# A change to a kernel

A Trainium2 kernel in Tile for eight cores. Each change is traced through the code before it is run; then its result is given, and at the end why.

## The inputs

The reference program's inputs, by name, type and shape, before any split over the cores:

~~~text
x: bfloat16 [4, 32, 32, 16]
L0_conv_M: bfloat16 [32, 32, 1, 32, 32, 1]
L0_conv_Wp: bfloat16 [32, 32, 1, 32, 32, 1]
L0_conv_G: bfloat16 [32, 32, 3, 3, 16, 16]
L1_conv_M: bfloat16 [32, 32, 1, 32, 32, 1]
L1_conv_Wp: bfloat16 [32, 32, 1, 32, 32, 1]
L1_conv_G: bfloat16 [32, 32, 3, 3, 16, 16]
L2_conv_M: bfloat16 [32, 32, 1, 32, 32, 1]
L2_conv_Wp: bfloat16 [32, 32, 1, 32, 32, 1]
L2_conv_G: bfloat16 [32, 32, 3, 3, 16, 16]
L3_conv_h0: bfloat16 [16, 16, 1, 1]
L3_conv_numerators: bfloat16 [4, 16, 16, 8, 8]
L3_conv_denumerator: bfloat16 [16, 16, 8, 8]
~~~

## The kernel

This version passes the check below.

~~~python
import numpy as np
import ml_dtypes
import concourse.bass as bass
import concourse.tile as tile
from concourse import mybir
BF = mybir.dt.bfloat16
F32 = mybir.dt.float32
ALU = mybir.AluOpType
AF = mybir.ActivationFunctionType
AX = mybir.AxisListType
ET = mybir.EngineType
EPS = 1e-5
CORES = ("core_a", "core_b", "hbm")
N_STAGES = 12
OFFS = (0, 1, 2, 3)
def input_shard_spec():
    spec = {}
    for l in range(3):
        spec[f"L{l}_conv_M"] = (CORES, None, None, None, None, None)
        spec[f"L{l}_conv_Wp"] = (CORES, None, None, None, None, None)
        spec[f"L{l}_conv_G"] = (CORES, None, None, None, None, None)
    spec["L3_conv_h0"] = (None, CORES, None, None)
    spec["L3_conv_numerators"] = (None, None, CORES, None, None)
    spec["L3_conv_denumerator"] = (None, CORES, None, None)
    return spec
def _tables():
    bf = ml_dtypes.bfloat16
    p = np.arange(128)
    t = {}
    t["ident"] = np.eye(128, dtype=np.float32).astype(bf)
    slot = np.where(p % 32 < 24, p % 32, 0)
    t["dmask"] = (slot[:, None] == np.arange(24)[None, :]).astype(np.float32)
    t["jf"] = np.concatenate(
        [p[:, None] // 16 == np.arange(8)[None, :], -1.0 * (p[:, None] % 16 == np.arange(16)[None, :])],
        axis=1).astype(np.float32)
    tt, c = (p // 16) % 2, p % 16
    gm = np.zeros((128, 2, 8), np.float32)
    gm[p, tt, c // 2] = 1.0
    t["gmask"] = gm.reshape(128, 16)
    same = (c[:, None] // 2 == c[None, :] // 2)
    t["gsum"] = (same / 2048.0).astype(np.float32)
    neg = np.zeros((4, 16, 32, 16), np.float32)
    for k in range(16):
        neg[:, k, :, k] = -1.0
    t["negi"] = neg.reshape(4, 16, 512).astype(bf)
    t["neg1"] = np.broadcast_to(-np.eye(16, dtype=np.float32).reshape(1, 256), (128, 256)).astype(bf)
    k1, k2 = np.meshgrid(np.arange(32), np.arange(17), indexing="ij")
    k1, k2 = k1.ravel().astype(np.float64), k2.ravel().astype(np.float64)
    tw = np.zeros((65, 2, 640), np.float64)
    w0 = 2 * np.pi / 32
    for s in range(8):
        for u in range(8):
            ph = w0 * (k1 * (s + 1) + k2 * (u + 1))
            tw[s * 8 + u, 0, :544] = np.cos(ph)
            tw[s * 8 + u, 1, :544] = -np.sin(ph)
    for s, u in [(0, j) for j in range(9)] + [(j, 0) for j in range(1, 9)]:
        ph = w0 * (k1 * s + k2 * u)
        tw[64, 0, :544] += np.cos(ph)
        tw[64, 1, :544] += -np.sin(ph)
    tw[64, 0, 544:] = 1.0
    tw = tw.reshape(65, 1280)
    hi = tw.astype(bf)
    t["tw"] = np.stack([hi, (tw - hi.astype(np.float64)).astype(bf)], axis=1).reshape(65, 2560)
    wk = np.where((k2 == 0) | (k2 == 16), 1.0, 2.0) / 1024.0
    s, u = np.meshgrid(np.arange(32), np.arange(32), indexing="ij")
    s, u = s.ravel(), u.ravel()
    ph = w0 * (k1[:, None] * s[None, :] + k2[:, None] * u[None, :])
    ic = np.zeros((2, 640, 1024), np.float64)
    ic[0, :544] = wk[:, None] * np.cos(ph)
    ic[1, :544] = -wk[:, None] * np.sin(ph)
    t["ic"] = ic.reshape(2, 5, 128, 1024).transpose(2, 1, 0, 3).reshape(128, 10240).astype(np.float32).astype(bf)
    u4, v = p // 32, p % 32
    sel = np.zeros((128, 8, 4, 4), np.float32)
    sel[p, v % 8, u4, v // 8] = 1.0
    t["sel"] = sel.reshape(128, 128).astype(bf)
    ri = np.zeros((8, 128, 4, 4, 32), np.float32)
    v8, i = p // 16, p % 16
    for r in range(8):
        for vb in range(4):
            for q in range(128):
                if i[q] // 2 == r:
                    ri[r, q, vb, i[q] % 2, vb * 8 + v8[q]] = 1.0
    t["ri"] = ri.reshape(8, 128, 512).astype(bf)
    return t
def kernel(tc, ins, outs):
    nc = tc.nc
    out = outs[0]
    tabs = {k: nc.inline_tensor(v, name=f"tab_{k}") for k, v in _tables().items()}
    hp = nc.dram_tensor("h_pad", [16, 2, 32, 64], BF)
    from contextlib import ExitStack
    with ExitStack() as es:
        ctx = es.enter_context
        cst = ctx(tc.sbuf_pool(name="cst", bufs=1))
        wk = ctx(tc.sbuf_pool(name="wk", bufs=2))
        dpool = ctx(tc.sbuf_pool(name="dpool", bufs=3))
        img = ctx(tc.sbuf_pool(name="img", bufs=2))
        psc = ctx(tc.psum_pool(name="psc", bufs=8))
        clk = {"pe": 0.0, "a": 0.0, "d": 0.0}
        freed = []
        def bank(shape, dt):
            if len(freed) >= 8:
                clk["pe"] = max(clk["pe"], freed[-8])
            freed.append(clk["pe"] + 700)
            return psc.tile(shape, dt, name="cv")
        def const(name, shape, dt, src, eng):
            tl = cst.tile(shape, dt, name=name)
            eng.dma_start(out=tl[:], in_=src)
            return tl
        X = [[cst.tile([128, 8, 16], BF, name=f"x_{l}_{b}") for b in range(4)] for l in range(3)]
        XO = [[cst.tile([128, 16], BF, name=f"xo_{l}_{b}") for b in range(4)] for l in range(3)]
        XT = [None] + [[cst.tile([128, 8, 128], BF, name=f"xt_{l}_{b}") for b in range(4)] for l in (1, 2)]
        XW = [[None] * 4 for l in range(3)]
        RX = [cst.tile([128, 8, 16], BF, name=f"rx_{b}") for b in range(4)]
        YL = cst.tile([64, 8, 32], BF, name="yl")
        x = ins["x"]
        def load_x(b, eng):
            eng.dma_start(out=X[0][b][:], in_=x[b].rearrange("(k u) v c -> (u v) k c", u=4))
        G = [cst.tile([128, 5, 512], BF, name=f"g_{l}") for l in range(3)]
        taps = {0: (0, 1), 1: (3, 4), 2: (6, 7), 3: (2, 5), 4: (8, None)}
        def load_g(l, engs):
            src = ins[f"L{l}_conv_G"].rearrange("r j h w c f -> r (h w c) j f")
            n = 0
            def go(out, in_):
                nonlocal n
                engs[n % len(engs)].dma_start(out=out, in_=in_)
                n += 1
            for r in range(4):
                lo = 32 * r
                dst = G[l][lo:lo + 32].rearrange("p k (j f) -> p k j f", f=16)
                for k in range(3):
                    go(dst[:, k], src[r, 48 * k:48 * k + 32])
                go(dst[0:16, 3], src[r, 32:48])
                go(dst[16:32, 3], src[r, 80:96])
                go(dst[0:16, 4], src[r, 128:144])
                go(G[l][lo + 16:lo + 32, 4, :], tabs["negi"][r])
        ones = cst.tile([128, 128], BF, name="ones")
        nc.vector.memset(ones[:], 1.0 / 2048)
        eps = cst.tile([128, 1], F32, name="eps")
        nc.vector.memset(eps[:], EPS)
        warm = cst.tile([128, 1], F32, name="warm")
        load_x(0, nc.sync)
        ident = const("ident", [128, 128], BF, tabs["ident"][:, :], nc.scalar)
        gnat = cst.tile([128, 10, 16, 16], BF, name="gnat")
        nc.sync.dma_start(
            out=gnat[:, 0:9].rearrange("p t c f -> p (t c f)"), in_=ins["L0_conv_G"].rearrange("r j h w c f -> (r j) (h w c f)"))
        nc.scalar.activation(warm[:], eps[:], AF.Sqrt)
        gmask = const("gmask", [128, 2, 8], F32, tabs["gmask"][:, :].rearrange("p (a g) -> p a g", a=2), nc.sync)
        nc.sync.dma_start(out=gnat[:, 9].rearrange("p c f -> p (c f)"), in_=tabs["neg1"][:, :])
        load_x(1, nc.sync)
        WN, MN, WT, MT, RS = {}, {}, {}, {}, {}
        WB = {}
        def load_wb(l, eng):
            WB[l] = wk.tile([128, 4, 1024], BF, name="wb")
            src = ins[f"L{l}_conv_Wp"].rearrange("i j a p q b -> i j (a p q b)")
            for r in range(4):
                eng.dma_start(out=WB[l][:, r, :], in_=src[r, 24:32].unsqueeze(1).to_broadcast([8, 16, 1024]))
        load_wb(0, nc.sync)
        def load_wm(l, eng):
            MN[l] = wk.tile([128, 1024], BF, name="mnat")
            WN[l] = wk.tile([128, 1024], BF, name="wnat")
            eng.dma_start(out=MN[l][:], in_=ins[f"L{l}_conv_M"].rearrange("i j a p q b -> (i j) (a p q b)"))
            eng.dma_start(out=WN[l][:], in_=ins[f"L{l}_conv_Wp"].rearrange("i j a p q b -> (i j) (a p q b)"))
        load_x(2, nc.sync)
        load_wm(0, nc.sync)
        load_x(3, nc.sync)
        pid = nc.sync.partition_id()
        for b in range(4):
            nc.sync.dma_start(
                out=XO[0][b][:], in_=x[b, bass.ds(pid * 4, 4)].rearrange("u v c -> (u v) c"))
        dmask = const("dmask", [128, 24], F32, tabs["dmask"][:, :], nc.sync)
        jf = const("jf", [128, 24], F32, tabs["jf"][:, :], nc.sync)
        WZ = [cst.tile([128, 8, 4, 32], BF, name=f"wz_{i}") for i in range(2)]
        FZ = [cst.tile([128, 4, 32], F32, name=f"fz_{i}") for i in range(2)]
        for z in WZ + FZ:
            nc.gpsimd.memset(z[:], 0.0)
        one1 = cst.tile([128, 1], BF, name="one1")
        nc.gpsimd.memset(one1[:], 1.0)
        Q = []
        for i in range(2):
            pair = []
            for h in range(2):
                q = cst.tile([128, 34, 34], BF, name=f"q_{i}_{h}")
                (nc.gpsimd if i else nc.vector).memset(q[:], 0.0)
                pair.append(q)
            Q.append(pair)
        SP = {}
        AD, IMG, R, D, ACC, ST, XD, F = {}, {}, {}, {}, {}, {}, {}, {}
        def use(eng, ns):
            k = "a" if eng is nc.scalar else "d" if eng is nc.vector else None
            if k:
                clk[k] = max(clk[k], clk["pe"]) + ns
        XZ = []
        def zeros_late():
            for b in range(4):
                if not b:
                    HS["hs"] = cst.tile([128, 8, 64], BF, name="hs")
                    nc.gpsimd.memset(HS["hs"][:], 0.0)
                z = cst.tile([128, 240], BF, name=f"xz_{b}")
                nc.gpsimd.memset(z[:], 0.0)
                XZ.append(z)
        def gturn(k):
            dst = G[0][:, k].bitcast(F32).rearrange("p (j f) -> p f j", f=8)
            t0, t1 = taps[k][0], taps[k][1] if taps[k][1] is not None else 9
            src = gnat[:].rearrange("p t c f -> p (t c f)").bitcast(F32).rearrange(
                "p (t c f) -> p f t c", c=16, f=8)[:, :, t0:t1 + 1:t1 - t0, :]
            nc.vector.transpose(dst, src)
        def warm_pe(n):
            junk = bank([128, 512], F32)
            for _ in range(n):
                nc.tensor.matmul(junk[:, 0:128], ones[:], ones[:], start=True, stop=True)
        def turn(l, which):
            nat = (MN if which == "m" else WN)[l]
            ps = bank([128, 8, 128], BF)
            for k in range(8):
                nc.tensor.transpose(ps[:, k, :], nat[:, 128 * k:128 * k + 128], ident[:])
            if which == "m":
                tl = wk.tile([128, 8, 128], BF, name="mt")
                MT[l] = tl
                nc.scalar.copy(tl[:], ps[:])
                use(nc.scalar, 1000)
            else:
                WT[l] = WZ[l % 2]
                nc.vector.tensor_copy(
                    WT[l][:, :, :, 0:24], ps[:].rearrange("p k (r j) -> p k r j", r=4)[:, :, :, 0:24])
                use(nc.vector, 600)
        def rowsum(l):
            ps = bank([128, 1], F32)
            for k in range(8):
                nc.tensor.matmul(ps[:], MT[l][:, k, :], one1[:], start=(k == 0), stop=(k == 7))
            RS[l] = wk.tile([128, 1], F32, name="rs")
            nc.scalar.copy(RS[l][:], ps[:])
        def square(l, b, eng):
            x2 = wk.tile([128, 128], BF, name="x2")
            xf = X[l][b][:].rearrange("p k c -> p (k c)")
            eng.tensor_tensor(out=x2[:], in0=xf, in1=xf, op=ALU.mult)
            ST[l, b] = [x2]
            use(eng, 400)
        def moments(l, b):
            x2 = ST[l, b][0]
            xf = X[l][b][:].rearrange("p k c -> p (k c)")
            ps = bank([128, 2, 128], F32)
            clk["pe"] += 300
            nc.tensor.matmul(ps[:, 0, :], ones[:], xf, start=True, stop=True)
            nc.tensor.matmul(ps[:, 1, :], ones[:], x2[:], start=True, stop=True)
            me = wk.tile([128, 2, 8], F32, name="me")
            nc.vector.tensor_reduce(
                out=me[:], in_=ps[:].rearrange("p q (k g e) -> p q g k e", k=8, g=8), axis=AX.XY, op=ALU.add)
            ST[l, b].append(me)
            use(nc.vector, 330)
        def variance(l, b, eng):
            me = ST[l, b][1]
            va = wk.tile([128, 8], F32, name="va")
            eng.tensor_tensor(out=va[:], in0=me[:, 0], in1=me[:, 0], op=ALU.mult)
            eng.tensor_tensor(out=va[:], in0=me[:, 1], in1=va[:], op=ALU.subtract)
            eng.tensor_scalar(out=va[:], in0=va[:], scalar1=0.0, scalar2=None, op0=ALU.max)
            ST[l, b].append(va)
        def root(l, b):
            sq = wk.tile([128, 8], F32, name="sq")
            nc.scalar.activation(sq[:], ST[l, b][2][:], AF.Sqrt, bias=eps[:])
            ST[l, b].append(sq)
            use(nc.scalar, 200)
        def affine(l, b, eng):
            _, me, _, sq = ST[l, b]
            ad = cst.tile([128, 2, 8], F32, name=f"ad_{l}_{b}")
            nc.vector.reciprocal(ad[:, 0], sq[:])
            nc.vector.scalar_tensor_tensor(
                out=ad[:, 1], in0=me[:, 0], scalar=-1.0, in1=ad[:, 0], op0=ALU.mult, op1=ALU.mult)
            AD[l, b] = ad
            use(nc.vector, 200)
            pr = wk.tile([128, 2, 2, 8], F32, name="pr")
            eng.tensor_tensor(
                out=pr[:], in0=ad[:].unsqueeze(2).to_broadcast([128, 2, 2, 8]),
                in1=gmask[:].unsqueeze(1).to_broadcast([128, 2, 2, 8]), op=ALU.mult)
            ST[l, b].append(pr)
        def columns(l, b):
            pr = ST[l, b][4]
            sd = wk.tile([128, 4], F32, name="sd")
            src = pr[:].rearrange("p a h g -> p (a h) g")
            nc.vector.tensor_reduce(out=sd[:], in_=src, axis=AX.X, op=ALU.add)
            ST[l, b].append(sd)
            use(nc.vector, 100)
        def widen(l, b, eng):
            xd = wk.tile([128, 8, 8, 16], BF, name="xd", bufs=3)
            eng.tensor_copy(xd[:], X[l][b][:].unsqueeze(2).to_broadcast([128, 8, 8, 16]))
            XD[l, b] = xd
            use(eng, 335)
        def planes(l, b, rows=((0, 32),)):
            sd = ST[l, b][5]
            pss = []
            for i in range(1 if b else 2):
                xd = XD[l, b]
                ps = bank([128, 32, 32], BF)
                for k in range(8):
                    nc.tensor.transpose(
                        ps[:, 4 * k:4 * k + 4, :].rearrange("p u v -> p (u v)"),
                        xd[:, k].rearrange("p a c -> p (a c)"), ident[:])
                pss.append(ps)
            q0, q1 = Q[(l * 4 + b) % 2]
            clk["pe"] += 700
            IMG[l, b] = [None] * 3
            for lo, hi in rows:
                nc.vector.tensor_scalar(
                    out=q1[:, 1 + lo:1 + hi, 1:33], in0=pss[0][:, lo:hi], scalar1=sd[:, 1:2], scalar2=sd[:, 3:4],
                    op0=ALU.mult, op1=ALU.add)
                use(nc.vector, 720)
                nc.scalar.activation(
                    q0[:, 1 + lo:1 + hi, 1:33], pss[-1][:, lo:hi], AF.Identity, bias=sd[:, 2:3], scale=sd[:, 0:1])
                clk["a"] = max(clk["a"], clk["d"])
                use(nc.scalar, 1100)
                yield
        def plane_of(l, b, half):
            sd = ST[l, b][5]
            src = XT[l][b][:].rearrange("p r (u v) -> p (r u) v", v=32)
            q = Q[(l * 4 + b) % 2][half]
            if half:
                nc.scalar.activation(
                    q[:, 1:33, 1:33], src, AF.Identity, bias=sd[:, 3:4], scale=sd[:, 1:2])
                use(nc.scalar, 1100)
            else:
                IMG[l, b] = [None] * 3
                nc.gpsimd.tensor_scalar(
                    out=q[:, 1:33, 1:33], in0=src, scalar1=sd[:, 0:1], scalar2=sd[:, 2:3],
                    op0=ALU.mult, op1=ALU.add)
        def planes_all(l, b):
            list(planes(l, b))
        def taps_of(l, b, n, eng, lo=0, hi=34):
            q0, q1 = Q[(l * 4 + b) % 2]
            rows = 34 if n == 0 else 32
            hi = min(hi, rows)
            if lo == 0:
                IMG[l, b][n] = img.tile([128, rows, 32], BF, name=f"i{n}")
            t = IMG[l, b][n]
            in0 = (q0[:, :, 0:32], q0[:, 0:32, 2:34], q0[:, 2:34, 2:34])[n]
            in1 = (q1[:, :, 1:33], q1[:, 1:33, 2:34], q1[:, 1:33, 1:33])[n]
            eng.tensor_tensor(out=t[:, lo:hi], in0=in0[:, lo:hi], in1=in1[:, lo:hi], op=ALU.add)
            use(eng, 20 * (hi - lo))
        def first(l, bs):
            n = len(bs)
            ps = bank([128, n, 16], F32)
            clk["pe"] += 200 * n
            for i, b in enumerate(bs):
                for k in range(8):
                    nc.tensor.matmul(ps[:, i], MT[l][:, k, :], X[l][b][:, k, :], start=(k == 0), stop=(k == 7))
            f = wk.tile([128, n, 8, 2], F32, name=f"f{n}", bufs=2)
            nc.scalar.copy(f[:].rearrange("p n g e -> p n (g e)"), ps[:])
            use(nc.scalar, 100)
            for i, b in enumerate(bs):
                F[l, b] = f[:, i]
        def first_end(l, b):
            f, ad = F[l, b], AD[l, b]
            sh = [128, 8, 2]
            nc.gpsimd.tensor_tensor(out=f, in0=f, in1=ad[:, 0].unsqueeze(2).to_broadcast(sh), op=ALU.mult)
            t = wk.tile([128, 8], F32, name="ft")
            nc.gpsimd.tensor_scalar(out=t[:], in0=ad[:, 1], scalar1=RS[l][:], scalar2=None, op0=ALU.mult)
            nc.gpsimd.tensor_tensor(out=f, in0=f, in1=t[:].unsqueeze(2).to_broadcast(sh), op=ALU.add)
            r = cst.tile([128, 16], F32, name=f"r_{l}_{b}")
            nc.gpsimd.tensor_tensor(out=r[:], in0=f.rearrange("p g e -> p (g e)"), in1=XO[l][b][:], op=ALU.add)
            R[l, b] = r
        def wpart(l, b, ks):
            if 0 in ks:
                ACC[l, b] = bank([128, 24, 16], F32)
            acc = ACC[l, b][:].rearrange("p j f -> p (j f)")
            for k in ks:
                if k == 7:
                    for r in range(4):
                        nc.tensor.matmul(
                            acc[32 * r:32 * r + 32, 0:16], FZ[b % 2][:, r, :], jf[:, 8:24],
                            start=False, stop=False, tile_position=(0, 32 * r))
                for r in range(4):
                    nc.tensor.matmul(
                        acc[32 * r:32 * r + 32, :], WT[l][:, k, r, :],
                        D[l, b, k // 4][:, r, 384 * (k % 4):384 * (k % 4) + 384],
                        start=(k == 0), stop=(k == 7), tile_position=(0, 32 * r))
            clk["pe"] += 197 * len(ks) + 330
        def fuse(l, b, eng):
            sp = SP[l, b]
            ss = wk.tile([128, 4], F32, name="ss")
            eng.tensor_tensor(out=ss[:], in0=sp[:, :, 0], in1=sp[:, :, 1], op=ALU.add)
            eng.tensor_tensor(
                out=FZ[b % 2][:, :, 24:32], in0=ss[:].unsqueeze(2).to_broadcast([128, 4, 8]),
                in1=jf[:, 0:8].unsqueeze(1).to_broadcast([128, 4, 8]), op=ALU.mult)
        def wend(l, b, fast):
            acc = ACC[l, b]
            xn = XO[l + 1][b][:] if l < 2 else XZ[b][:, 112:128]
            pr = wk.tile([128, 24, 16], F32, name="prod")
            mask = dmask[:].unsqueeze(2).to_broadcast([128, 24, 16])
            if fast:
                nc.vector.tensor_tensor(out=pr[:], in0=acc[:], in1=mask, op=ALU.mult)
                sec = wk.tile([128, 16], F32, name="sec")
                nc.vector.tensor_reduce(out=sec[:], in_=pr[:].rearrange("p j f -> p f j"), axis=AX.X, op=ALU.add)
                nc.vector.tensor_tensor(out=xn, in0=R[l, b][:], in1=sec[:], op=ALU.subtract)
            else:
                nc.scalar.copy(pr[:], acc[:])
                use(nc.scalar, 400)
                tt = nc.gpsimd.tensor_tensor
                tt(out=pr[:], in0=pr[:], in1=mask, op=ALU.mult)
                for n in (12, 6, 3):
                    tt(out=pr[:, 0:n], in0=pr[:, 0:n], in1=pr[:, n:2 * n], op=ALU.add)
                for n in (1, 2):
                    tt(out=pr[:, 0], in0=pr[:, 0], in1=pr[:, n], op=ALU.add)
                tt(out=xn, in0=R[l, b][:], in1=pr[:, 0], op=ALU.subtract)
            freed[-1] = max(freed[-1], clk["a"])
            if l < 2:
                share(X[l + 1][b], xn, sems[4 * l + b])
                xw = wk.tile([128, 8, 16], BF, name="xw")
                nc.gpsimd.tensor_copy(xw[:], xn.unsqueeze(1).to_broadcast([128, 8, 16]))
                XW[l + 1][b] = xw
        def turn_own(l, b):
            ps = bank([128, 128], BF)
            nc.tensor.transpose(ps[:], XW[l][b][:].rearrange("p a c -> p (a c)"), ident[:])
            xt = wk.tile([128, 128], BF, name="xto")
            nc.scalar.copy(xt[:], ps[:])
            use(nc.scalar, 250)
            share(XT[l][b], xt[:], sems[14 + 4 * (l - 1) + b])
        def share(dst, src, sem, pat="R p f -> S p R f"):
            inc = cc.remote_dma_broadcast_einops(dst[:], src, remote_sem=sem, repeat=pat)
            cc.wait_inc(sem, inc, acquire=[dst[:]])
        HS = {}
        def filt_load():
            HS["tw"] = const("tw", [65, 2, 2, 640], BF, tabs["tw"][:, :].rearrange("p (h a f) -> p h a f", h=2, a=2), nc.sync)
            HS["ic"] = const(
                "big", [128, 5, 2, 1024], BF, tabs["ic"][:, :].rearrange("p (q a f) -> p q a f", q=5, a=2), nc.sync)
            HS["sel"] = const("sel", [128, 8, 16], BF, tabs["sel"][:, :].rearrange("p (a f) -> p a f", a=8), nc.sync)
            HS["gsum"] = const("gsum", [128, 128], F32, tabs["gsum"][:, :], nc.sync)
            HS["ri"] = const(
                "ri", [128, 4, 128], BF, tabs["ri"][bass.ds(pid, 1)].rearrange("o p (a f) -> p (o a) f", a=4), nc.sync)
            nat = cst.tile([64, 64], BF, name="tapnat")
            nc.sync.dma_start(out=nat[0:32], in_=ins["L3_conv_denumerator"].rearrange("i j s t -> (i j) (s t)"))
            nc.sync.dma_start(out=nat[32:64], in_=ins["L3_conv_numerators"][0].rearrange("i j s t -> (i j) (s t)"))
            h0 = cst.tile([32, 1], BF, name="h0")
            nc.sync.dma_start(out=h0[:], in_=ins["L3_conv_h0"].rearrange("i j a b -> (i j) (a b)"))
            HS["nat"], HS["h0"] = nat, h0
        def filt_spec():
            tp = cst.tile([65, 64], BF, name="taps")
            nc.gpsimd.memset(tp[64:65, 0:32], 1.0)
            nc.gpsimd.memset(tp[64:65, 32:64], 0.0)
            ps = bank([64, 64], BF)
            nc.tensor.transpose(ps[:], HS["nat"][:], ident[0:64, 0:64])
            nc.scalar.copy(tp[0:64, :], ps[:])
            HS["tp"] = tp
        def filt_freq():
            tp = HS["tp"]
            sp = cst.tile([128, 5, 2, 64], F32, name="spec")
            for lo, hi in ((0, 4), (4, 5)):
                ps = bank([128, hi - lo, 2, 64], F32)
                for q in range(lo, hi):
                    for a in range(2):
                        for h in range(2):
                            nc.tensor.matmul(ps[:, q - lo, a, :], HS["tw"][:, h, a, 128 * q:128 * q + 128], tp[:],
                                             start=(h == 0), stop=(h == 1))
                nc.scalar.copy(sp[:, lo:hi], ps[:])
            ar, br = sp[:, :, 0, 0:32], sp[:, :, 0, 32:64]
            ai, bi = sp[:, :, 1, 0:32], sp[:, :, 1, 32:64]
            tt = nc.gpsimd.tensor_tensor
            t = [cst.tile([128, 5, 32], F32, name=f"ht{i}") for i in range(4)]
            tt(out=t[0][:], in0=ar, in1=ar, op=ALU.mult)
            tt(out=t[1][:], in0=ai, in1=ai, op=ALU.mult)
            tt(out=t[0][:], in0=t[0][:], in1=t[1][:], op=ALU.add)
            HS["fr"] = (ar, br, ai, bi, t)
        def filt_rec(q):
            t = HS["fr"][4]
            nc.vector.reciprocal(t[0][:, q], t[0][:, q])
        def filt_re():
            ar, br, ai, bi, t = HS["fr"]
            tt = nc.gpsimd.tensor_tensor
            hh = cst.tile([128, 5, 2, 32], BF, name="hh")
            tt(out=t[1][:], in0=br, in1=ar, op=ALU.mult)
            tt(out=t[2][:], in0=bi, in1=ai, op=ALU.mult)
            tt(out=t[1][:], in0=t[1][:], in1=t[2][:], op=ALU.add)
            tt(out=hh[:, :, 0, :], in0=t[1][:], in1=t[0][:], op=ALU.mult)
            HS["hh"] = hh
        def filt_im():
            ar, br, ai, bi, t = HS["fr"]
            tt = nc.gpsimd.tensor_tensor
            hh = HS["hh"]
            tt(out=t[2][:], in0=bi, in1=ar, op=ALU.mult)
            tt(out=t[3][:], in0=br, in1=ai, op=ALU.mult)
            tt(out=t[2][:], in0=t[2][:], in1=t[3][:], op=ALU.subtract)
            tt(out=hh[:, :, 1, :], in0=t[2][:], in1=t[0][:], op=ALU.mult)
        def filt_taps():
            ps = bank([128, 256], F32)
            n = 0
            for q in range(5):
                for a in range(2):
                    for g in range(4):
                        nc.tensor.matmul(
                            ps[32 * g:32 * g + 32, :], HS["hh"][:, q, a, :], HS["ic"][:, q, a, 256 * g:256 * g + 256],
                            start=(n == 0), stop=(n == 9), tile_position=(0, 32 * g))
                    n += 1
            hs = HS["hs"]
            nc.scalar.copy(hs[:, :, 32:64], ps[:].rearrange("p (u v) -> p u v", v=32))
            nc.vector.tensor_scalar(
                out=hs[0:32, 0, 32:33], in0=ps[0:32, 0:1], scalar1=HS["h0"][:], scalar2=None, op0=ALU.add)
            for g in range(4):
                nc.sync.dma_start(
                    out=hp[:, :, 8 * g:8 * g + 8, :].rearrange("i j u m -> (i j) u m"), in_=hs[32 * g:32 * g + 32])
            pw = cst.tile([128, 64, 56], BF, name="pw")
            for v8 in range(8):
                nc.sync.dma_start(
                    out=pw[16 * v8:16 * v8 + 16],
                    in_=hp[:, :, :, 8 - v8:64 - v8].rearrange("i j u m -> i (j u) m"))
            HS["pw"] = pw
        def filt_blocks(vb):
            if vb == 0:
                HS["p4"] = cst.tile([128, 4, 32, 2, 32], BF, name="big")
                HS["n3"] = cst.tile([128, 4, 4, 32], BF, name="n3")
            nc.gpsimd.tensor_copy(
                HS["p4"][:, vb].rearrange("p u j t -> p j u t"),
                HS["pw"][:, :, 24 - 8 * vb:56 - 8 * vb].rearrange("p (j u) t -> p j u t", j=2))
        def spread(b):
            ps = bank([128, 16], F32)
            for rho in range(8):
                nc.tensor.matmul(
                    ps[:], XZ[b][:, 112 - 16 * rho:240 - 16 * rho], HS["sel"][:, rho, :],
                    start=(rho == 0), stop=(rho == 7))
            xs = cst.tile([128, 16], BF, name=f"xs_{b}")
            nc.scalar.copy(xs[:], ps[:])
            use(nc.scalar, 200)
            share(RX[b], xs[:], sems[8 + b])
        def sums(b):
            s3 = cst.tile([128, 2], F32, name=f"s3_{b}")
            xf = RX[b][:].rearrange("p r f -> p (r f)")
            junk = wk.tile([128, 128], BF, name="junk")
            nc.scalar.activation(junk[:], xf, AF.Square, accum_out=s3[:, 1:2])
            nc.vector.tensor_reduce(out=s3[:, 0:1], in_=xf, axis=AX.X, op=ALU.add)
            use(nc.scalar, 400)
            use(nc.vector, 200)
            HS["s3", b] = s3
        def group(b):
            ps = bank([128, 2], F32)
            nc.tensor.matmul(ps[:], HS["gsum"][:], HS["s3", b][:], start=True, stop=True)
            me = cst.tile([128, 2], F32, name=f"me3_{b}")
            nc.vector.tensor_copy(me[:], ps[:])
            va = cst.tile([128, 2], F32, name=f"va3_{b}")
            nc.vector.tensor_scalar(
                out=va[:, 0:1], in0=me[:, 0:1], scalar1=me[:, 0:1], scalar2=me[:, 1:2], op0=ALU.mult, op1=ALU.min)
            nc.vector.tensor_scalar(out=va[:, 1:2], in0=me[:, 1:2], scalar1=EPS, scalar2=None, op0=ALU.add)
            sq = cst.tile([128, 1], F32, name=f"sq3_{b}")
            nc.scalar.activation(sq[:], va[:, 0:1], AF.Sqrt, bias=va[:, 1:2], scale=-1.0)
            HS["g3", b] = (me, sq)
            use(nc.scalar, 200)
            use(nc.vector, 250)
        def norm(b):
            me, sq = HS["g3", b]
            ad = cst.tile([128, 2], F32, name=f"ad3_{b}")
            nc.vector.reciprocal(ad[:, 0:1], sq[:])
            nc.vector.tensor_scalar(
                out=ad[:, 1:2], in0=me[:, 0:1], scalar1=ad[:, 0:1], scalar2=-1.0, op0=ALU.mult, op1=ALU.mult)
            src = RX[b][:].rearrange("p r (u w) -> p w (r u)", w=4)
            nc.vector.tensor_scalar(
                out=HS["n3"][:, :, b, :], in0=src, scalar1=ad[:, 0:1], scalar2=ad[:, 1:2], op0=ALU.mult, op1=ALU.add)
            use(nc.vector, 400)
        def last(lo, hi, sem):
            nb = hi - lo
            y = bank([128, nb, 32], F32)
            for w in range(4):
                for b in range(lo, hi):
                    nc.tensor.matmul(
                        y[:, b - lo, :], HS["ri"][:, w, :], RX[b][:].rearrange("p r (u w) -> p w (r u)", w=4)[:, w],
                        start=(w == 0 and b == lo), stop=False)
            for m in range(16):
                for w in range(4):
                    nc.tensor.matmul(
                        y[:, :, 2 * m:32], HS["p4"][:, w, 2 * m:2 * m + 2].rearrange("p d j t -> p (d j t)"),
                        HS["n3"][:, w, lo:hi, 0:32 - 2 * m], start=False, stop=(m == 15 and w == 3))
            yh = cst.tile([64, nb, 33], F32, name=f"yh_{lo}")
            nc.gpsimd.memset(yh[:], 0.0)
            nc.scalar.copy(yh[:, :, 1:33], y[64:128])
            ys = cst.tile([64, nb, 32], BF, name=f"ys_{lo}")
            nc.vector.tensor_tensor(out=ys[:], in0=y[0:64], in1=yh[:, :, 0:32], op=ALU.add)
            if nb == 1:
                dst, src, pat = YL, ys[:, 0, :], "R p f -> S p R f"
            else:
                dst, src, pat = YA3, ys[:], "R p b f -> S p R b f"
            share(dst, src, sem, pat)
        def store(b):
            o = wk.tile([32, 32, 8, 2], BF, name="osb", bufs=4)
            for h in range(2):
                z = bank([32, 4, 64], BF)
                for r in range(4):
                    src = YL[:, 4 * h + r, :] if b == 3 else YA3[:, 4 * h + r, b, :]
                    nc.tensor.transpose(z[:, r, :], src, ident[0:64, 0:64])
                dst, src = o[:, :, 4 * h:4 * h + 4, :], z[:].rearrange("s r (j t) -> s t r j", j=2)
                if h:
                    nc.scalar.copy(dst, src)
                else:
                    nc.vector.tensor_copy(dst, src)
            nc.sync.dma_start(out=out[b].rearrange("s t c -> s (t c)"), in_=o[:].rearrange("s t r j -> s (t r j)"))
        YA3 = cst.tile([64, 8, 3, 32], BF, name="ya3")
        bufs_in = [X[l][b][:] for l in range(1, 3) for b in range(4)] + [XT[l][b][:] for l in (1, 2) for b in range(4)] + [RX[b][:] for b in range(4)] + [YA3[:], YL[:]]
        with tc.collective(replica_groups=[list(range(8))], shared_outs=bufs_in, sems=22) as cc:
            with tc.manual_schedule(engines={ET.PE, ET.Activation, ET.DVE, ET.Pool}):
                sems = list(cc.sems)
                vec, pool = nc.vector, nc.gpsimd
                warm_pe(14)
                square(0, 0, vec)
                widen(0, 0, vec)
                moments(0, 0)
                warm_pe(12)
                variance(0, 0, vec)
                root(0, 0)
                gturn(0)
                affine(0, 0, vec)
                columns(0, 0)
                pl = planes(0, 0, ((0, 18), (18, 32)))
                next(pl)
                warm_pe(18)
                widen(0, 1, pool)
                square(0, 1, pool)
                square(0, 2, pool)
                gturn(1)
                taps_of(0, 0, 0, vec, 0, 19)
                gturn(2)
                taps_of(0, 0, 1, vec, 0, 18)
                gturn(3)
                taps_of(0, 0, 2, vec, 0, 17)
                gturn(4)
                list(pl)
                taps_of(0, 0, 2, pool, 17, 34)
                taps_of(0, 0, 0, vec, 19, 34)
                taps_of(0, 0, 1, vec, 18, 34)
                moments(0, 1)
                variance(0, 1, pool)
                clk["d"] = 3000
                hooks = {}
                def at(st, chunk, fn, *a):
                    hooks.setdefault(8 * st + chunk, []).append((fn, a))
                for st in range(N_STAGES):
                    l, b = divmod(st, 4)
                    l2, b2 = divmod(st + 2, 4)
                    l1, b1 = divmod(st + 1, 4)
                    l0, b0 = divmod(st - 1, 4)
                    prep2 = l2 < 3
                    c1 = 1 if st else 3
                    if st:
                        at(st, 1, fuse, l0, b0, pool)
                    if prep2 and st:
                        at(st, 0, square, l2, b2, pool)
                    if l1 == 0:
                        at(st, c1, planes_all, l1, b1)
                    elif l1 < 3:
                        at(st, 0, plane_of, l1, b1, 0)
                        at(st, 1, plane_of, l1, b1, 1)
                    if st >= 2 and st - 2 < 8:
                        at(st, 1, turn_own, (st - 2) // 4 + 1, b2)
                    if prep2:
                        at(st, c1, moments, l2, b2)
                    if 0 < l1 < 3:
                        at(st, 1, taps_of, l1, b1, 0, vec)
                        at(st, 1, taps_of, l1, b1, 1, vec)
                    if prep2:
                        if l2 < 3 and st:
                            at(st, 1, first, l2, [b2] if st > 1 else [0, 1, 2, 3])
                        at(st, c1, variance, l2, b2, pool)
                    if st:
                        at(st, 1, wpart, l0, b0, range(8))
                        if st == 1:
                            at(st, 1, first_end, 0, 0)
                        at(st, 1, wend, l0, b0, st == N_STAGES - 1)
                    if l1 < 3:
                        if not l1:
                            at(st, c1 + 1, taps_of, l1, b1, 0, vec)
                            at(st, c1 + 2, taps_of, l1, b1, 1, vec)
                    if prep2:
                        at(st, c1 + 1, root, l2, b2)
                        at(st, 4 if st else 5, affine, l2, b2, pool)
                    if l1 < 3:
                        at(st, 4, taps_of, l1, b1, 2, pool)
                    if prep2:
                        at(st, 6, columns, l2, b2)
                        if l2 < 3:
                            if l2 == 0:
                                at(st, 6, widen, l2, b2, vec)
                            if st:
                                at(st, 7, first_end, l2, b2)
                            if st == 1:
                                at(st, 2, first_end, l2, 1)
                                at(st, 3, first_end, l2, 2)
                at(0, 3, turn, 0, "w")
                at(0, 6, turn, 0, "m")
                at(0, 1, root, 0, 1)
                at(0, 2, affine, 0, 1, pool)
                hooks[8 * 0 + 3].insert(0, (columns, (0, 1)))
                hooks[8 * 1 + 1].insert(1, (rowsum, (0,)))
                for l in (1, 2):
                    at(4 * l - 4, 2, load_g, l, [nc.sync])
                    at(4 * l - 4, 2, load_wm, l, nc.sync)
                    at(4 * l - 2, 2, load_wb, l, nc.sync)
                    hooks[8 * (4 * l - 3) + 1].insert(2, (turn, (l, "m")))
                    hooks[8 * (4 * l - 2) + 1].insert(1, (rowsum, (l,)))
                    hooks[8 * (4 * l) + 1].insert(1, (turn, (l, "w")))
                at(1, 2, filt_load)
                at(1, 5, zeros_late)
                at(3, 5, filt_spec)
                at(4, 5, filt_freq)
                for q in range(5):
                    at(5, 2 + q, filt_rec, q)
                at(5, 7, filt_re)
                at(6, 3, filt_im)
                at(7, 1, filt_taps)
                for st, chunk, vb in ((9, 5, 0), (10, 5, 1), (11, 2, 2), (11, 4, 3)):
                    at(st, chunk, filt_blocks, vb)
                hooks[8 * 10 + 1].insert(1, (spread, (0,)))
                hooks[8 * 11 + 1].insert(0, (spread, (1,)))
                at(10, 7, sums, 0)
                hooks[8 * 11 + 1].insert(0, (group, (0,)))
                at(11, 2, norm, 0)
                at(11, 4, spread, 2)
                at(11, 5, sums, 1)
                at(11, 6, sums, 2)
                at(11, 7, group, 1)
                at(11, 7, group, 2)
                at(11, 7, wpart, 2, 3, range(0, 5))
                hooks[8 * 11 + 7].append((norm, (1,)))
                hooks[8 * 11 + 7].append((norm, (2,)))
                ps_of, slot_of = {}, {}
                def own_unit(r, n):
                    return r if n // 4 < 2 * N_STAGES - 1 else min(r, 2)
                fused_at = sorted(5 * n + 4 + OFFS[r] for r in range(4) for n in range(8 * N_STAGES)
                                  if n % 4 == own_unit(r, n))
                total = 8 * N_STAGES
                for t in range(5 * total + max(OFFS)):
                    if t % 5 == 0:
                        for fn, a in hooks.pop(t // 5, []):
                            fn(*a)
                    for r in range(4):
                        tau = t - OFFS[r]
                        if not 0 <= tau < 5 * total:
                            continue
                        n, k = divmod(tau, 5)
                        st, u = divmod(n, 8)
                        l, b = divmod(st, 4)
                        h, u = divmod(u, 4)
                        fused = u == own_unit(r, n)
                        u -= u > own_unit(r, n)
                        if k == 0:
                            ps_of[r] = bank([128, 512], F32)
                            slot_of[r] = len(freed) - 1
                            if r == 0 and n % 4 == 0:
                                D[l, b, h] = dpool.tile([128, 4, 1536], BF, name="d")
                                if h == 0:
                                    SP[l, b] = wk.tile([128, 4, 2], F32, name="sp", bufs=3)
                        ps = ps_of[r]
                        im = IMG[l, b][max(0, k - 2)][32 * r:32 * r + 32]
                        dy = k if k < 3 else 0
                        g = G[l][32 * r:32 * r + 32, k, :]
                        if fused:
                            nc.tensor.matmul(
                                ps[:], g[:, 384:512],
                                im[:, 16 * h + dy:16 * h + dy + 16, :].rearrange("p u v -> p (u v)"),
                                start=(k == 0), stop=(k == 4), tile_position=(32 * r, 0))
                        else:
                            for c in range(4):
                                lo, hi = max(512 * u, 384 * c), min(512 * u + 512, 384 * c + 384)
                                if lo < hi:
                                    y = 16 * h + 4 * c + dy
                                    nc.tensor.matmul(
                                        ps[:, lo - 512 * u:hi - 512 * u],
                                        im[:, y:y + 4, :].rearrange("p u v -> p (u v)"),
                                        g[:, lo - 384 * c:hi - 384 * c],
                                        start=(k == 0 and lo == 512 * u),
                                        stop=(k == 4 and hi == 512 * u + 512), tile_position=(32 * r, 0))
                        if k == 4 and fused:
                            junk = wk.tile([128, 512], BF, name="fj")
                            nc.vector.scalar_tensor_tensor(
                                out=junk[:], in0=ps[:], scalar=0.0, in1=WB[l][:, r, 512 * h:512 * h + 512],
                                op0=ALU.min, op1=ALU.mult, accum_out=SP[l, b][:, r, h:h + 1])
                            clk["d"] = max(clk["d"], clk["pe"] + 330) + 602
                            freed[slot_of[r]] = clk["d"] + 60
                        elif k == 4:
                            d = D[l, b, h][:, r, 512 * u:512 * u + 512]
                            now = clk["pe"] + 330
                            while fused_at and fused_at[0] < t:
                                fused_at.pop(0)
                            due = now + 263 * (fused_at[0] - t) if fused_at else 1e12
                            done = max(clk["d"], now) + 598
                            if done + max(0, done - due) < max(clk["a"], now) + 478:
                                clk["d"] = max(clk["d"], now) + 598
                                freed[slot_of[r]] = clk["d"] + 60
                                nc.vector.tensor_scalar(
                                    out=d, in0=ps[:], scalar1=-1.0, scalar2=0.0, op0=ALU.mult, op1=ALU.max)
                            else:
                                clk["a"] = max(clk["a"], now) + 478
                                freed[slot_of[r]] = clk["a"] + 60
                                nc.scalar.activation(d, ps[:], AF.Relu, scale=-1.0)
                    clk["pe"] += 263
                fuse(2, 3, vec)
                wpart(2, 3, range(5, 8))
                wend(2, 3, True)
                spread(3)
                last(0, 3, sems[12])
                sums(3)
                group(3)
                norm(3)
                last(3, 4, sems[13])
                for b in range(4):
                    store(b)
~~~

## The check

Each version is built for the chip and then run in the instruction-level simulator with its race detector on. The run must end, and the outputs must be finite and agree with the reference within bounds. A version can fail by a data race, a semaphore race, a deadlock, NaN or inf, wrong values, a read of memory that it has not written, or a refusal by the build. The simulator fills memory that was never written with NaN and refuses most reads of bytes that still belong to an earlier tile. Tile gives a tile its slot at its first write; tiles of one tag take their slots in the order in which the code first writes them, while other ready work may be reordered; a deadlock over slots is found when the kernel is built.

## Change 1, to the kernel above

~~~diff
--- before.py
+++ after.py
@@ -94,14 +94,19 @@
         wk = ctx(tc.sbuf_pool(name="wk", bufs=2))
         dpool = ctx(tc.sbuf_pool(name="dpool", bufs=3))
         img = ctx(tc.sbuf_pool(name="img", bufs=2))
-        psc = ctx(tc.psum_pool(name="psc", bufs=8))
+        psc = ctx(tc.psum_pool(name="psc", bufs=1))
         clk = {"pe": 0.0, "a": 0.0, "d": 0.0}
-        freed = []
-        def bank(shape, dt):
-            if len(freed) >= 8:
-                clk["pe"] = max(clk["pe"], freed[-8])
-            freed.append(clk["pe"] + 700)
-            return psc.tile(shape, dt, name="cv")
+        freed = [0.0] * 8
+        held = set()
+        def bank(shape, dt, keep=None):
+            i = min((i for i in range(8) if i not in held), key=lambda i: freed[i])
+            if keep is not None:
+                held.add(i)
+                slot_of[keep] = i
+            clk["pe"] = max(clk["pe"], freed[i])
+            freed[i] = max(clk.values()) + 700
+            return psc.tile(shape, dt, name=f"cv{i}")
+        slot_of = {}
         def const(name, shape, dt, src, eng):
             tl = cst.tile(shape, dt, name=name)
             eng.dma_start(out=tl[:], in_=src)
@@ -358,7 +363,7 @@
             R[l, b] = r
         def wpart(l, b, ks):
             if 0 in ks:
-                ACC[l, b] = bank([128, 24, 16], F32)
+                ACC[l, b] = bank([128, 24, 16], F32, "acc")
             acc = ACC[l, b][:].rearrange("p j f -> p (j f)")
             for k in ks:
                 if k == 7:
@@ -399,7 +404,8 @@
                 for n in (1, 2):
                     tt(out=pr[:, 0], in0=pr[:, 0], in1=pr[:, n], op=ALU.add)
                 tt(out=xn, in0=R[l, b][:], in1=pr[:, 0], op=ALU.subtract)
-            freed[-1] = max(freed[-1], clk["a"])
+            held.discard(slot_of["acc"])
+            freed[slot_of["acc"]] = max(clk["pe"], clk["a"])
             if l < 2:
                 share(X[l + 1][b], xn, sems[4 * l + b])
                 xw = wk.tile([128, 8, 16], BF, name="xw")
@@ -713,7 +719,7 @@
                 at(11, 7, wpart, 2, 3, range(0, 5))
                 hooks[8 * 11 + 7].append((norm, (1,)))
                 hooks[8 * 11 + 7].append((norm, (2,)))
-                ps_of, slot_of = {}, {}
+                ps_of = {}
                 def own_unit(r, n):
                     return r if n // 4 < 2 * N_STAGES - 1 else min(r, 2)
                 fused_at = sorted(5 * n + 4 + OFFS[r] for r in range(4) for n in range(8 * N_STAGES)
@@ -734,8 +740,7 @@
                         fused = u == own_unit(r, n)
                         u -= u > own_unit(r, n)
                         if k == 0:
-                            ps_of[r] = bank([128, 512], F32)
-                            slot_of[r] = len(freed) - 1
+                            ps_of[r] = bank([128, 512], F32, r)
                             if r == 0 and n % 4 == 0:
                                 D[l, b, h] = dpool.tile([128, 4, 1536], BF, name="d")
                                 if h == 0:
@@ -760,6 +765,8 @@
                                         g[:, lo - 384 * c:hi - 384 * c],
                                         start=(k == 0 and lo == 512 * u),
                                         stop=(k == 4 and hi == 512 * u + 512), tile_position=(32 * r, 0))
+                        if k == 4:
+                            held.discard(slot_of[r])
                         if k == 4 and fused:
                             junk = wk.tile([128, 512], BF, name="fj")
                             nc.vector.scalar_tensor_tensor(
~~~

### Trace

1. The hunks, in order.
 - Pool `psc`: `bufs=8` becomes `bufs=1`, with tags `cv0` to `cv7` in place of `cv`. `freed` becomes a list of eight estimates. `held` and `slot_of` are new. `bank` takes `keep` and picks the unheld index with the lowest estimate.
 - `wpart`: `ACC` is allocated with `keep="acc"`.
 - `wend`: `held.discard(slot_of["acc"])`, then an estimate for that index.
 - The late `slot_of = {}` is dropped; `ps_of` stays.
 - Unit allocation: `bank([128, 512], F32, r)`, and the line `slot_of[r] = len(freed) - 1` goes.
 - At `k == 4`: `held.discard(slot_of[r])` before the evacuation.
 - No semaphore, operand shape, index or SBUF tile is altered.

2. Does the pool still fit? Eight tags with one buffer each, padded to one bank, make 8 x 2 KiB = 16 KiB per partition, which is the PSUM size. The largest tiles are `[128, 8, 128]` BF = 2048 bytes, `[128, 32, 32]` BF = 2048 bytes, `[128, 512]` F32 = 2048 bytes and `[128, 4, 2, 64]` F32 = 2048 bytes. None exceeds a bank. The name serves as the tag, as the per-index names in the `bufs=1` pool `cst` show (`x_{l}_{b}`).

3. Are the new names bound before use? `bank` reads `held`, `freed` and `clk`, all bound above it. `slot_of = {}` stands right after `bank` in the kernel's scope, before any call. `wend` reads `slot_of["acc"]` only after `wpart(..., ks)` with 0 in `ks`. The removed line now reads `ps_of = {}`, so nothing clears `slot_of` later. The string key and the keys 0 to 3 do not collide.

4. Central question: can a new tile take index i while an earlier tile of that tag still has accesses later in the code? With one slot, the new tile's first write on PE would wait for a read placed behind it, a deadlock under `manual_schedule` if that read needs PE work that also comes behind the write.
 Prologue by hand: `warm_pe(14)` takes 0 (estimate 700). `moments(0, 0)` takes 1, `warm_pe(12)` takes 2, since untouched indices still have estimate 0.0. `planes(0, 0, ...)` has `b == 0`, so it takes 3 and 4, writes both, reads rows 0 to 18 and yields. Before `list(pl)` the only allocation is `warm_pe(18)`, which takes 5. The remaining rows of 3 and 4 are then read. `moments(0, 1)` takes 6. So the one generator suspended with live, unheld tiles is not overtaken.

5. First main trips. At t=0 no hook is registered for chunk 0 of stage 0 (`square` needs `st`, and the planes go to chunk 3). r=0 takes 7, the last 0.0. At t=1 r=1 takes the lowest estimate, index 0, at 700. Index 0 held warm-up output that nobody reads, so its only accessor is PE, in earlier program order. At t=2 and t=3 r=2 and r=3 pick among 1 to 6, whose readers are all issued above. Each unit's index goes into `held`, so no hook can take it.

6. Does a unit's hold cover all its accesses? It opens at k=0 and adds through k=4. `held.discard(slot_of[r])` precedes the evacuation, but no `bank` call lies between it and the `scalar_tensor_tensor`, `tensor_scalar` or `activation` in the same trip. The next r in that same t may pick the index; its write is then after the evacuation in program order, and Tile makes it wait for that reader. The next unit for r starts at tau 5n+5, so `slot_of[r]` is not overwritten early.

7. Can `min` run over an empty set? At a hook (t%5==0), r=0 has just closed; r=1, 2, 3 have offsets 1, 2, 3 and are open: three held, plus `acc` between `wpart` and `wend`, four in all. After `wpart(2, 3, range(0, 5))` at stage 11 chunk 7, `acc` stays held beside up to four units: five. Three indices remain.

8. ACC across stages. In a middle trip, stage 5, `wpart(1, 0, range(8))` and `wend(1, 0, ...)` are consecutive in chunk 1; `wend` emits the read (`nc.scalar.copy(pr[:], acc[:])`) before the discard. At stage 11 the accumulator for (2, 2) closes in chunk 1. The one for (2, 3) opens in chunk 7 and is used by `wpart(2, 3, range(5, 8))` after the loop; its hold lasts until `wend(2, 3, True)`, which reads it on DVE before discarding. Only one accumulator is ever open, so a single key suffices.

9. The unheld callers besides `warm_pe`, whose tile nobody reads, and `planes`: `turn`, `rowsum`, `moments`, `first`, `turn_own`, `filt_spec`, each block of `filt_freq`, `filt_taps`, `spread`, `group`, `last` and `store` all write and read their tile before another allocation. `planes` takes two tiles only for `b == 0`, and `planes_all` is called with l1 = 0 and b1 = 1, 2, 3 (l1 > 0 goes to `plane_of`), so one tile there. Thus equal estimates returning the same index twice hurts nobody; the second write just waits.

10. Does reuse disturb accumulation? The Trainium skill's page "PSUM — Partial Sum Buffer" states that a first matmul clears the written bits over the bank and the quadrants it writes. A unit's first matmul writes 128 partitions with start set, clearing the bank; the other column pieces at k=0 find clear bits and overwrite. `wpart` starts each quadrant separately at k=0. No two live tiles share a bank, and leftover bits from an earlier tenant are cleared by these starts.

11. Row tiles are the dangerous case: the same page warns that TensorE writes from different row tiles must not meet in one bank. Consider a bank passing from r=0 to r=1. Between the tenants stands an ACT or DVE evacuation that needs r=0's matmuls complete, and r=1's first write waits for that reader. Concurrent units hold different indices. The unread warm-up tiles are the exception: index 0 goes from `warm_pe(14)` to r=1. Between them PE runs `moments` and the transposes of `planes(0, 0)`, which wait for the DVE results behind `moments(0, 0)`; that reader waits for a PE matmul issued after the first warm-up, and matmuls complete in program order by the Trainium skill's page "TensorE: Matmul & The Clock Gate". Index 2 (`warm_pe(12)`) precedes those transposes likewise. Index 5 (`warm_pe(18)`) precedes `moments(0, 1)`, and its matmuls use the whole array rather than one of several 32-row tiles running side by side.

12. Do changed estimates matter elsewhere? `clk` steers whether DVE or ACT evacuates a unit. Both forms compute max(-x, 0) from PSUM into BF SBUF, and both are legal. Every dependency still points backwards in the emitted order, so no cycle arises; `share` calls and their semaphores are untouched.

13. Weighing: no fault was found. The riskiest access is the first matmul into an index just discarded at k=4; it is closed by the evacuation emitted directly after `held.discard(slot_of[r])`, which the single slot must wait for. The long-lived accumulator is closed by `held.add(i)`. The forecast is that the version passes; the residual doubt is the unread warm-up banks.

Verdict before the run: it passes the check (chance of passing: 90 in 100).

### Result

The version passed the check.

## Why change 1 passed

A near version deadlocked:

~~~text
concourse.bass_interp.DeadlockException: Deadlock detected!
Tile cv5_896 (needed by I-897, InstMatmult from kernel.py::370) is waiting for a slot of tag 'cv5' (without tag= or offset=, a tile's tag is its name) of pool 'psc' (bufs=1); all of that tag's slots are held by cv5_783.
Tile wb_3473 (needed by I-3474, InstDMACopy from kernel.py::156) is waiting for a slot of tag 'wb' (without tag= or offset=, a tile's tag is its name) of pool 'wk' (bufs=2); all of that tag's slots are held by wb_1518, wb_164.
If the tiles on a line above must be live at the same time, raise bufs= for their tag or give some of them another tag.
[cut]
~~~

From that version to this one (the hunks that bear on the fault; one other is left out):

~~~diff
--- before.py
+++ after.py
@@ -97,10 +97,15 @@
         psc = ctx(tc.psum_pool(name="psc", bufs=1))
         clk = {"pe": 0.0, "a": 0.0, "d": 0.0}
-        freed = []
-        def bank(shape, dt):
-            if len(freed) >= 8:
-                clk["pe"] = max(clk["pe"], freed[-8])
-            freed.append(clk["pe"] + 700)
-            return psc.tile(shape, dt, name=f"cv{len(freed) % 8}")
+        freed = [0.0] * 8
+        held = set()
+        def bank(shape, dt, keep=None):
+            i = min((i for i in range(8) if i not in held), key=lambda i: freed[i])
+            if keep is not None:
+                held.add(i)
+                slot_of[keep] = i
+            clk["pe"] = max(clk["pe"], freed[i])
+            freed[i] = max(clk.values()) + 700
+            return psc.tile(shape, dt, name=f"cv{i}")
+        slot_of = {}
         def const(name, shape, dt, src, eng):
             tl = cst.tile(shape, dt, name=name)
@@ -359,5 +364,5 @@
         def wpart(l, b, ks):
             if 0 in ks:
-                ACC[l, b] = bank([128, 24, 16], F32)
+                ACC[l, b] = bank([128, 24, 16], F32, "acc")
             acc = ACC[l, b][:].rearrange("p j f -> p (j f)")
             for k in ks:
@@ -400,5 +405,6 @@
                     tt(out=pr[:, 0], in0=pr[:, 0], in1=pr[:, n], op=ALU.add)
                 tt(out=xn, in0=R[l, b][:], in1=pr[:, 0], op=ALU.subtract)
-            freed[-1] = max(freed[-1], clk["a"])
+            held.discard(slot_of["acc"])
+            freed[slot_of["acc"]] = max(clk["pe"], clk["a"])
             if l < 2:
                 share(X[l + 1][b], xn, sems[4 * l + b])
@@ -735,6 +741,5 @@
                         u -= u > own_unit(r, n)
                         if k == 0:
-                            ps_of[r] = bank([128, 512], F32)
-                            slot_of[r] = len(freed) - 1
+                            ps_of[r] = bank([128, 512], F32, r)
                             if r == 0 and n % 4 == 0:
                                 D[l, b, h] = dpool.tile([128, 4, 1536], BF, name="d")
@@ -761,4 +766,6 @@
                                         start=(k == 0 and lo == 512 * u),
                                         stop=(k == 4 and hi == 512 * u + 512), tile_position=(32 * r, 0))
+                        if k == 4:
+                            held.discard(slot_of[r])
                         if k == 4 and fused:
                             junk = wk.tile([128, 512], BF, name="fj")
~~~

The weakest place is stage 1, chunk 1. When its hooks run, the units of r=1, r=2 and r=3 are open: allocated, but with matmuls still to be emitted. The hooks then call `bank` six times in order: `rowsum`, `turn`, `planes_all`, `moments`, `first`, `wpart`.

The near version named tiles `cv{len(freed) % 8}` in a `bufs=1` pool. Counting from r=1's unit, three units and six hook tiles make the sixth, `ACC`, the eighth name after it: the same tag. `ACC`'s first matmul waits for a slot whose owner's remaining matmuls come behind it in the scheduled PE order, and the owner's evacuation needs those matmuls. That agrees with the message, `cv5_896` needed by an `InstMatmult` and `cv5_783` holding; counted from the first call of `bank`, r=1's unit is the 45th name and `ACC` the 53rd, both `cv5`, and by the hunk's line numbers line 370 is the second matmul of `wpart`. The `wb` line is likely a consequence of PE standing still.

The version that passed keeps the live units out of the choice: `held.add(i)` at allocation, `i not in held` in `min`, and `held.discard(slot_of[r])` only at `k == 4`. Five names stay free for the hooks, whose short tiles are finished before the name returns. `ACC` is held until `wend`. In the first kernel all tiles shared `cv` with `bufs=8`, so any released slot could serve.

The deciding rule is the message's: a tile waits while every slot of its tag is held.

The trace in hindsight. The forecast was right. Steps 4, 6, 7 and 8 decided it: live tiles are held, and three names remain at the fullest point (four units and `acc`). Recounted, those figures stand. The trace never ran the fullest hook lists, chunk 1 of stages 1 and 2 with six allocations each; its general argument covers them.

Step 11 is false in "which wait for the DVE results behind `moments(0, 0)`": the transposes in `planes` read `xd`, written by `widen(0, 0, vec)`, which is emitted before `moments(0, 0)`. Step 6 is false, without harm, in "The next r in that same t may pick the index": with these offsets no unit opens after another closes in the same t, so the index is picked in a later t at the earliest. The pass settles in the simulator the doubt over the unread warm-up banks; on a chip it is not run. No step rested on left-out lines.

To carry over. When one rotating PSUM tag is split into single-slot tags, count the allocations made while a partly emitted tile is open, at the busiest hook, and check that the chosen name cannot be that tile's.
